# A change to a kernel

A Trainium2 kernel in raw Bass. Each change is traced through the code before it is run; then its result is given, and at the end why.

## The inputs

From the reference program:

~~~python
kernel_name = 'mk_dlrm_tower_d1_rec_r8_1ddd2b'
~~~

The reference program's inputs, by name, type and shape:

~~~text
dense_ctx: float32 [512, 16]
ids: int32 [512, 39]
tbl_0: float32 [1000, 16]
tbl_1: float32 [1250, 16]
tbl_2: float32 [1250, 16]
tbl_3: float32 [12500, 16]
tbl_4: float32 [125000, 16]
tbl_5: float32 [12500, 16]
tbl_6: float32 [1250, 16]
tbl_7: float32 [125000, 16]
tbl_8: float32 [1250, 16]
tbl_9: float32 [12500, 16]
tbl_10: float32 [1000, 16]
tbl_11: float32 [12500, 16]
tbl_12: float32 [1250, 16]
tbl_13: float32 [12500, 16]
tbl_14: float32 [1250, 16]
tbl_15: float32 [12500, 16]
tbl_16: float32 [125000, 16]
tbl_17: float32 [12500, 16]
tbl_18: float32 [125000, 16]
tbl_19: float32 [12500, 16]
tbl_20: float32 [125000, 16]
tbl_21: float32 [1000, 16]
tbl_22: float32 [12500, 16]
tbl_23: float32 [12500, 16]
tbl_24: float32 [1250, 16]
tbl_25: float32 [1000, 16]
tbl_26: float32 [125000, 16]
tbl_27: float32 [1250, 16]
tbl_28: float32 [125000, 16]
tbl_29: float32 [12500, 16]
tbl_30: float32 [1000, 16]
tbl_31: float32 [1250, 16]
tbl_32: float32 [1000, 16]
tbl_33: float32 [1250, 16]
tbl_34: float32 [125000, 16]
tbl_35: float32 [1000, 16]
tbl_36: float32 [1000, 16]
tbl_37: float32 [1250, 16]
tbl_38: float32 [1250, 16]
W_top1: float32 [400, 512]
b_top1: float32 [512]
W_top2: float32 [512, 256]
b_top2: float32 [256]
W_top3: float32 [256, 1]
L0_rec_f0: float32 [1521, 128]
L0_rec_f1: float32 [4992, 128]
L0_rec_f2: float32 [4992, 128]
~~~

## The kernel

This version passes the check below.

~~~python
import concourse.bass as bass
from concourse import mybir
from contextlib import ExitStack
F0, D, MAPS = 39, 16, 128
B, CB, SB = 512, 32, 8
CHUNKS = B // CB
COLS = CB * D
SUBS = CB // SB
BT, PER_BT = 128, 128 // CB
PAIR, PAIRS = 2 * CB, B // (2 * CB)
PARTS = 3
FQ, XQ = (F0 + 3) // 4, 32
FH, XH = 2 * FQ, 2 * XQ
SHIFTS = (F0 + 1) // 2
T0 = (SHIFTS + 2) // 3
T0_ROWS = [min(3, SHIFTS - 3 * t) * F0 for t in range(T0)]
FG = (F0 + 3) // 4
GG = MAPS // 32
H1, H2 = 512, 256
GROUPS = 5
HALVES = SUBS * GROUPS
V_FIELDS = [(8 * i, 8 * i + 4) for i in range(GROUPS)]
A_FIELDS = [(8 * i + 4, min(8 * i + 8, F0)) for i in range(GROUPS)]
LAST_A = A_FIELDS[-1][1] - A_FIELDS[-1][0]
MACS = 1 + 4 * (GROUPS - 1)
TAIL = 5
W1_PIECES = [(0, 4), (4, 8), (8, 10)]
GATHER_AT, GATHER_STEPS = 3, 21
PAIR_AT = (0, 2, 4, 6, 8, 10, 12)
Z0_AT = tuple(h + 1 for h in PAIR_AT)
X1_AT = tuple(h + 2 for h in PAIR_AT)
X1_HI_AT, X1_LO_AT = X1_AT[-1] + 1, X1_AT[-1] + 2
XC_AT = 10
OUT2_AT, H1_AT, H2_AT, Y_AT = range(12, 23), 24, 26, 35
S_START = (3, 9, 5, 5)
SPLIT_AT = (6, 9, 11, 13)
X0_TURN_AT = (14, 16)
SEL_A = 0
SEL_B = SEL_A + 3 * F0
SEL_F = SEL_B + T0 * 3 * F0
SEL_3 = SEL_F + FG * 128
IDB = SEL_3 + F0 + 1
SEL_COLS = IDB + 128
def s_at(k):
    return [[S_START[k % PER_BT] + i + 2 * s for s in range(SUBS)] for i in range(2)]
def mac_count(tile, i, j):
    return MACS * tile + (1 if i == 0 else 1 + 4 * (i - 1) + j + 1)
def group_before(tile, i, back):
    return (tile, i - back) if i >= back else (tile - 1, i - back + GROUPS)
def dlrm_tower(nc, dense_t, ids, table_rows, first_ids, first_table_rows, tables, w0a, w0b, w1, w2, wt1, wt1d,
               wt2, wt3, bt1, bt2, sel, eye_mask, x1_dram, y):
    fp32, bf16, f32r, i32 = mybir.dt.float32, mybir.dt.bfloat16, mybir.dt.float32r, mybir.dt.int32
    ALU, ACT, AX = mybir.AluOpType, mybir.ActivationFunctionType, mybir.AxisListType
    with ExitStack() as ctx:
        def sb(name, shape, dt=fp32):
            return ctx.enter_context(nc.sbuf_tensor(name, shape, dt))
        def bank(name):
            return ctx.enter_context(nc.psum_tensor(name, [128, 512], fp32))
        def sem(name):
            return ctx.enter_context(nc.semaphore(name))
        sel_sb = sb("sel_sb", [128, SEL_COLS], bf16)
        sel_a = sel_sb[:, SEL_A:SEL_A + 3 * F0]
        eye_sb = sb("eye_sb", [128, 128 + SB])
        mask = eye_sb[:, 128:128 + SB]
        w0_sb = sb("w0_sb", [3 * F0, T0, MAPS])
        w1_hi = sb("w1_hi", [128, 4 * FG, MAPS], f32r)
        w1_lo = sb("w1_lo", [128, 4 * FG, MAPS], f32r)
        w2_sb = sb("w2_sb", [128, F0, MAPS])
        wt1_sb = sb("wt1_sb", [128, 3, H1])
        wt1d_sb = sb("wt1d_sb", [D, H1])
        wt2_sb = sb("wt2_sb", [128, H1 // 128, H2])
        wt3_sb = sb("wt3_sb", [128, H2 // 128])
        bt1_sb = sb("bt1_sb", [128, H1 // 128])
        bt2_sb = sb("bt2_sb", [128, H2 // 128])
        dense_sb = sb("dense_sb", [D, B])
        ids_sb = sb("ids_sb", [128, PAIRS, FH], i32)
        table_rows_sb = sb("table_rows_sb", [128, 1, FH], i32)
        ids_now = sb("ids_now", [128, 1, FH], i32)
        first_ids_sb = sb("first_ids_sb", [128, 2, FQ], i32)
        first_table_rows_sb = sb("first_table_rows_sb", [128, 1, FQ], i32)
        e_first = sb("e_first", [128, 2, FQ, D])
        e_sb = sb("e_sb", [128, FH, D])
        e_rest = sb("e_rest", [128, D, FH])
        e_parts = sb("e_parts", [128, D, XH], bf16)
        x0t = sb("x0t", [128, 4, COLS], bf16)
        x0c = sb("x0c", [128, 4, SUBS, F0 + 1])
        a_sb = sb("a_sb", [3 * F0, COLS])
        z0_sb = sb("z0_sb", [3 * F0, 2, COLS])
        z_first = sb("z_first", [3 * F0, T0, COLS])
        w0_raw = sb("w0_raw", [3 * F0, 2, T0, MAPS])
        x1_hi = sb("x1_hi", [128, 2, COLS], f32r)
        x1_lo = sb("x1_lo", [128, 2, COLS], f32r)
        scaled = sb("scaled", [128, 2, GROUPS, 4, MAPS])
        sums = sb("sums", [128, 2, 4, MAPS])
        pace = sb("pace", [128, 1, FH], i32)
        x2t = sb("x2t", [128, 2, SUBS, MAPS])
        diag_sb = sb("diag_sb", [128, 2, SB, F0 + 1])
        s_sb = sb("s_sb", [128, 4 * FG, BT])
        out0 = sb("out0", [128, B])
        out2 = sb("out2", [128, BT])
        h1_sb = sb("h1_sb", [128, H1 // 128, BT])
        h2_sb = sb("h2_sb", [128, H2 // 128, BT])
        y_sb = sb("y_sb", [1, B])
        v_ps = [bank("v_ps0"), bank("v_ps1")]
        a_ps = [bank("a_ps0"), bank("a_ps1")]
        pair_ps = bank("pair_ps")
        x1_ps = bank("x1_ps")
        turn_ps = bank("turn_ps")
        s_ps = bank("s_ps")
        first_banks = [pair_ps, s_ps]
        w1_banks = v_ps + a_ps
        consts_in = sem("consts_in")
        first_ids_in = sem("first_ids_in")
        ids_in = sem("ids_in")
        w0_in = sem("w0_in")
        w1_in = [sem(f"w1_in{p}") for p in range(len(W1_PIECES))]
        late_in = sem("late_in")
        first_ids_moved = sem("first_ids_moved")
        first_in = [sem("first_in0"), sem("first_in1")]
        first_step = sem("first_step")
        first_split = sem("first_split")
        ids_moved = sem("ids_moved")
        e_in = sem("e_in")
        e_step = sem("e_step")
        e_split = sem("e_split")
        turned = sem("turned")
        x0t_ready = sem("x0t_ready")
        x0c_done = sem("x0c_done")
        x0c_ready = sem("x0c_ready")
        w0_ready = sem("w0_ready")
        w1_turned = sem("w1_turned")
        w1_hi_ready = sem("w1_hi_ready")
        w1_lo_ready = sem("w1_lo_ready")
        pads_ready = sem("pads_ready")
        a_done = sem("a_done")
        a_ready = sem("a_ready")
        pair_done = sem("pair_done")
        z0_ready = sem("z0_ready")
        x1_step = sem("x1_step")
        x1_hi_ready = sem("x1_hi_ready")
        x1_lo_ready = sem("x1_lo_ready")
        sum0_done = sem("sum0_done")
        v_done = sem("v_done")
        a_group_done = sem("a_group_done")
        macs = sem("macs")
        scaled_ready = sem("scaled_ready")
        tail_step = sem("tail_step")
        x2t_ready = sem("x2t_ready")
        diag_ready = sem("diag_ready")
        s_done = sem("s_done")
        s_ready = sem("s_ready")
        out2_done = sem("out2_done")
        out2_ready = sem("out2_ready")
        h1_done = sem("h1_done")
        h1_ready = sem("h1_ready")
        h2_done = sem("h2_done")
        h2_ready = sem("h2_ready")
        y_done = sem("y_done")
        y_ready = sem("y_ready")
        y_stored = sem("y_stored")
        def parts_of(e, part):
            return e[:, :, :].rearrange("p d (u r) -> p d u r", u=2)[:, :, :, FQ * part:min(FQ * (part + 1), XQ)]
        LATE = 8
        def exists(t, k):
            return not isinstance(t, int) or 0 <= 4 * t + k < CHUNKS
        def slots(eng, one, first=None):
            one(0, -2)
            if first:
                first()
            for k in range(-1, PER_BT + 1):
                one(0, k)
            with eng.Fori(1, B // BT - 1) as t:
                for k in range(1, PER_BT + 1):
                    one(t, k)
            for k in range(1, PER_BT + 1):
                one(B // BT - 1, k)
            one(B // BT, 1)
        def mlp_step(t, k, h):
            if k == PER_BT:
                return t, h
            if k == 1 and (not isinstance(t, int) or t > 0):
                return t - 1, HALVES + h
            return None, None
        def tile_of(t, k, s):
            return SUBS * 4 * t + SUBS * k + s
        block = ctx.enter_context(nc.Block())
        @block.sync
        def _(sp):
            sp.dma_start(first_ids_sb[:, :, :], first_ids).then_inc(first_ids_in, 16)
            sp.dma_start(first_table_rows_sb[:, :, :], first_table_rows).then_inc(first_ids_in, 16)
            sp.dma_start(sel_sb[:, 0:SEL_F], sel.bitcast(bf16)[:, 0:SEL_F]).then_inc(consts_in, 16)
            sp.dma_start(sel_sb[:, SEL_3:SEL_COLS], sel.bitcast(bf16)[:, SEL_3:SEL_COLS]).then_inc(consts_in, 16)
            sp.dma_start(eye_sb[:, :], eye_mask).then_inc(consts_in, 16)
            for p, (lo, hi) in enumerate(W1_PIECES):
                sp.dma_start(s_sb[:, GG * lo:GG * hi, :], w1[:, GG * lo:GG * hi, :]).then_inc(w1_in[p], 16)
            sp.dma_start(w0_raw[:, 0, :, :], w0a).then_inc(w0_in, 16)
            sp.dma_start(w0_raw[:, 1, :, :], w0b).then_inc(w0_in, 16)
            sp.dma_start(ids_sb[:, :, :], ids).then_inc(ids_in, 16)
            sp.dma_start(table_rows_sb[:, :, :], table_rows).then_inc(ids_in, 16)
            sp.wait_ge(first_in[1], 16 * FQ)
            sp.dma_start(w2_sb[:, :, :], w2).then_inc(late_in, 16)
            sp.dma_start(wt1_sb[:, :, :], wt1).then_inc(late_in, 16)
            sp.dma_start(wt1d_sb[:, :], wt1d).then_inc(late_in, 16)
            sp.dma_start(wt2_sb[:, :, :], wt2).then_inc(late_in, 16)
            sp.dma_start(wt3_sb[:, :], wt3).then_inc(late_in, 16)
            sp.dma_start(bt1_sb[:, :], bt1).then_inc(late_in, 16)
            sp.dma_start(bt2_sb[:, :], bt2).then_inc(late_in, 16)
            sp.dma_start(dense_sb[:, :], dense_t).then_inc(late_in, 16)
            sp.wait_ge(y_ready, B // BT)
            sp.dma_start(y, y_sb[:, :]).then_inc(y_stored, 16)
            sp.wait_ge(y_stored, 16)
        @block.gpsimd
        def _(pool):
            nc.gpsimd.memset(e_sb[:, FH - 1, :], 0.0).then_inc(pads_ready, 1)
            nc.gpsimd.memset(e_first[:, :, FQ - 1, :], 0.0).then_inc(pads_ready, 1)
            nc.gpsimd.memset(parts_of(e_parts, PARTS), 0.0).then_inc(pads_ready, 1)
            nc.gpsimd.memset(x0c[:, :, :, F0:F0 + 1], 1.0).then_inc(pads_ready, 1)
            pool.wait_ge(first_ids_in, 32)
            nc.gpsimd.tensor_tensor(first_ids_sb[:, :, :], first_ids_sb[:, :, :],
                                    first_table_rows_sb[:, :, :].broadcast_to([128, 2, FQ]),
                                    ALU.add).then_inc(first_ids_moved, 1)
            pool.wait_ge(pads_ready, 4)
            pool.wait_ge(first_ids_moved, 1)
            for n in range(2):
                for i in range(FQ):
                    rows = 128 if 3 * FQ + i < F0 else 3 * XQ
                    pool.indirect_dma_start(
                        out=e_first[0:rows, n, i, :], out_offset=None, in_=tables,
                        in_offset=bass.IndirectOffsetOnAxis(ap=first_ids_sb[0:rows, n, i:i + 1], axis=0))\
                        .then_inc(first_in[n], 16)
            pool.wait_ge(ids_in, 32)
            pool.wait_ge(consts_in, 48)
            def gather(pair, step):
                if step == 0:
                    if not isinstance(pair, int) or pair > 1:
                        pool.wait_ge(e_split, pair - 1)
                    nc.gpsimd.tensor_tensor(ids_now[:, :, :], ids_sb[:, bass.ds(pair, 1), :],
                                            table_rows_sb[:, :, :], ALU.add).then_inc(ids_moved, 1)
                    return
                for i in range(FH * (step - 1) // (GATHER_STEPS - 1), FH * step // (GATHER_STEPS - 1)):
                    rows = 128 if FH + i < F0 else XH
                    pool.indirect_dma_start(
                        out=e_sb[0:rows, i, :], out_offset=None, in_=tables,
                        in_offset=bass.IndirectOffsetOnAxis(ap=ids_now[0:rows, 0, i:i + 1], axis=0)).then_inc(e_in, 16)
            def slot(t, k):
                diag_at, copy_at = s_at(k)
                for h in range(HALVES):
                    if k % 2 == 1 and h == GATHER_AT + 1 and exists(t, k + 3):
                        pool.wait_ge(ids_moved, 2 * t + (k + 3) // 2)
                    if h in diag_at and exists(t, k - 1):
                        s = diag_at.index(h)
                        before = tile_of(t, k - 1, s)
                        pool.wait_ge(x0c_ready, 4 * t + k)
                        if not isinstance(t, int) or before >= 2:
                            pool.wait_ge(s_done, before - 1)
                        nc.gpsimd.tensor_tensor(
                            diag_sb[:, s % 2, :, :],
                            x0c[:, (k - 1) % 4, s:s + 1, :].broadcast_to([128, SB, F0 + 1]),
                            mask.rearrange("p (b a) -> p b a", a=1).broadcast_to([128, SB, F0 + 1]),
                            ALU.mult).then_inc(diag_ready, 1)
                    if k % 2 == 1 and h == GATHER_AT + 1 and exists(t, k + 3):
                        nc.gpsimd.tensor_tensor(pace[:, :, :], table_rows_sb[:, :, :], table_rows_sb[:, :, :],
                                                ALU.add)
                    if k % 2 == 1 and h >= GATHER_AT and exists(t, k + 3):
                        gather(2 * t + (k + 3) // 2, h - GATHER_AT)
                    step = h + HALVES - GATHER_AT
                    if k % 2 == 0 and k > -2 and step < GATHER_STEPS and exists(t, k + 2):
                        gather(2 * t + (k + 2) // 2, step)
            slots(pool, slot)
        @block.scalar
        def _(act):
            def turn_out(n):
                act.wait_ge(turned, n + 1)
                nc.scalar.activation(x0t[:, n, :].rearrange("p (s d b) -> p d s b", s=SUBS, d=D),
                                     turn_ps[:, :].rearrange("p (d s b) -> p d s b", d=D, s=SUBS),
                                     ACT.Copy).then_inc(x0t_ready, 1)
            def round_w1(p):
                lo, hi = W1_PIECES[p]
                for r in range(4):
                    act.wait_ge(w1_turned, 4 * p + r + 1)
                    nc.scalar.activation(w1_hi[:, 4 * lo + r:4 * hi:4, :],
                                         w1_banks[r][:, 0:(hi - lo) * MAPS].rearrange("p (i m) -> p i m", m=MAPS),
                                         ACT.Copy).then_inc(w1_hi_ready, 1)
            round_w1(0)
            round_w1(1)
            turn_out(0)
            def slot(t, k):
                diag_at, copy_at = s_at(k)
                for h in range(HALVES):
                    tile, step = mlp_step(t, k, h)
                    if h in copy_at and exists(t, k - 1):
                        s = copy_at.index(h)
                        act.wait_ge(s_done, tile_of(t, k - 1, s) + 1)
                        at = (k - 1) % PER_BT * CB + s * SB
                        nc.scalar.activation(s_sb[:, 0:F0 + 1, at:at + SB].rearrange("p f b -> p b f"),
                                             s_ps[:, 0:SB * (F0 + 1)].rearrange("p (b f) -> p b f", b=SB),
                                             ACT.Copy).then_inc(s_ready, 1)
                    if h == XC_AT + 1 and exists(t, k + 1):
                        act.wait_ge(x0c_done, 4 * t + k + 2)
                        if not isinstance(t, int) or 4 * t + k + 1 >= 4:
                            act.wait_ge(diag_ready, tile_of(t, k - 2, 0))
                            act.wait_ge(x2t_ready, tile_of(t, k - 2, 0))
                        nc.scalar.activation(x0c[:, (k + 1) % 4, :, 0:F0],
                                             turn_ps[:, 0:SUBS * F0].rearrange("p (s f) -> p s f", s=SUBS),
                                             ACT.Copy).then_inc(x0c_ready, 1)
                    if h == X1_HI_AT and exists(t, k + 1):
                        act.wait_ge(x1_step, T0 * (4 * t + k + 2))
                        nc.scalar.activation(x1_hi[:, (k + 1) % 2, :], x1_ps[:, :], ACT.Copy).then_inc(x1_hi_ready, 1)
                    if k % 2 == 0 and k > -2 and h - 1 in X0_TURN_AT and exists(t, k + 2):
                        part = X0_TURN_AT.index(h - 1)
                        act.wait_ge(turned, 4 * t + k + 2 + part + 1)
                        for q in range(2):
                            last = nc.scalar.activation(
                                x0t[:, (k + 2 + q) % 4, :].rearrange("p (s d b) -> p d s b", s=SUBS, d=D)
                                [:, D // 2 * part:D // 2 * (part + 1), :, :],
                                turn_ps[:, :].rearrange("p (d q s b) -> p d q s b", d=D // 2, q=2, s=SUBS)
                                [:, :, q, :, :], ACT.Copy)
                        last.then_inc(x0t_ready, 1)
                    if h == HALVES - 1 and k == -1:
                        turn_out(1)
                    if h == HALVES - 1 and exists(t, k + 2):
                        act.wait_ge(a_done, 4 * t + k + 3)
                        nc.scalar.activation(a_sb[:, :], pair_ps[0:3 * F0, :], ACT.Copy).then_inc(a_ready, 1)
                    if step == OUT2_AT[-1] + 1:
                        act.wait_ge(out2_done, tile + 1)
                        nc.scalar.activation(out2[:, :], s_ps[:, 0:BT], ACT.Copy).then_inc(out2_ready, 1)
                    if step == H1_AT + 1:
                        act.wait_ge(late_in, 16 * LATE)
                        act.wait_ge(h1_done, tile + 1)
                        for m in range(H1 // 128):
                            last = nc.scalar.activation(h1_sb[:, m, :], turn_ps[:, m * BT:(m + 1) * BT], ACT.Relu,
                                                        bias=bt1_sb[:, m:m + 1])
                        last.then_inc(h1_ready, 1)
                    if step == H2_AT + 1:
                        act.wait_ge(h2_done, tile + 1)
                        for m in range(H2 // 128):
                            last = nc.scalar.activation(h2_sb[:, m, :], s_ps[:, m * BT:(m + 1) * BT], ACT.Relu,
                                                        bias=bt2_sb[:, m:m + 1])
                        last.then_inc(h2_ready, 1)
                    if step == Y_AT + 1:
                        act.wait_ge(y_done, tile + 1)
                        row = tile * BT if isinstance(t, int) else act.snap(tile * BT)
                        nc.scalar.activation(y_sb[:, bass.ds(row, BT)], turn_ps[0:1, 0:BT],
                                             ACT.Copy).then_inc(y_ready, 1)
                    if exists(t, k):
                        s, i = h // GROUPS, h % GROUPS
                        n = HALVES * k + h
                        lo, hi = A_FIELDS[i]
                        if h == 0:
                            act.wait_ge(x0c_ready, 4 * t + k + 1)
                        if i == 0 and (not isinstance(t, int) or tile_of(t, k, s) >= 2):
                            act.wait_ge(x2t_ready, tile_of(t, k, s) - 1)
                        act.wait_ge(a_group_done, HALVES * 4 * t + n + 1)
                        for j in range(hi - lo):
                            last = nc.scalar.activation(scaled[:, s % 2, i, j, :],
                                                        a_ps[n % 2][:, j * MAPS:(j + 1) * MAPS], ACT.Copy,
                                                        scale=x0c[:, k % 4, s, lo + j:lo + j + 1])
                        last.then_inc(scaled_ready, 1)
            slots(act, slot, lambda: round_w1(2))
        @block.vector
        def _(dve):
            def split(step, whole, rest, part, step_done, before, split_done):
                if step == 0:
                    nc.vector.tensor_copy(part(0), whole).then_inc(step_done, 1)
                    dve.wait_ge(step_done, before + 1)
                if step == 1:
                    nc.vector.tensor_tensor(rest, whole, part(0), ALU.subtract).then_inc(step_done, 1)
                    dve.wait_ge(step_done, before + 2)
                if step == 2:
                    nc.vector.tensor_copy(part(1), rest).then_inc(step_done, 1)
                    dve.wait_ge(step_done, before + 3)
                if step == 3:
                    nc.vector.tensor_tensor(part(2), rest, part(1), ALU.subtract).then_inc(split_done, 1)
            def split_first(n):
                dve.wait_ge(first_in[n], 16 * FQ)
                for step in range(4):
                    split(step, e_first[:, n, :, :].rearrange("p i d -> p d i"), e_rest[:, :, FQ * n:FQ * (n + 1)],
                          lambda part: parts_of(e_parts, part)[:, :, n, :], first_step, 3 * n, first_split)
            def split_pair(pair, step):
                if step == 0:
                    dve.wait_ge(e_in, 16 * FH * pair)
                    dve.wait_ge(turned, 2 * pair)
                split(step, e_sb[:, :, :].rearrange("p (u i) d -> p d u i", u=2),
                      e_rest[:, :, :].rearrange("p d (u i) -> p d u i", u=2),
                      lambda part: parts_of(e_parts, part), e_step, 3 * (pair - 1), e_split)
            def low_w1(p):
                lo, hi = W1_PIECES[p]
                for r in range(4):
                    dve.wait_ge(w1_hi_ready, 4 * p + r + 1)
                    nc.vector.tensor_tensor(w1_lo[:, 4 * lo + r:4 * hi:4, :],
                                            w1_banks[r][:, 0:(hi - lo) * MAPS].rearrange("p (i m) -> p i m", m=MAPS),
                                            w1_hi[:, 4 * lo + r:4 * hi:4, :].bitcast(fp32),
                                            ALU.subtract).then_inc(w1_lo_ready, 1)
            low_w1(0)
            low_w1(1)
            dve.wait_ge(pads_ready, 4)
            split_first(0)
            dve.wait_ge(w0_in, 32)
            nc.vector.tensor_tensor(w0_sb[:, :, :], w0_raw[:, 0, :, :], w0_raw[:, 1, :, :],
                                    ALU.add).then_inc(w0_ready, 1)
            def sum_tile(t, k, s, step):
                tile = tile_of(t, k, s)
                part, acc = scaled[:, s % 2, :, :, :], sums[:, s % 2, :, :]
                if step == 0:
                    dve.wait_ge(scaled_ready, GROUPS * tile + 4)
                    nc.vector.tensor_tensor(part[:, 0:2, :, :], part[:, 0:2, :, :], part[:, 2:4, :, :],
                                            ALU.add).then_inc(tail_step, 1)
                if step == 1:
                    dve.wait_ge(tail_step, TAIL * tile + 1)
                    nc.vector.tensor_tensor(part[:, 0, :, :], part[:, 0, :, :], part[:, 1, :, :],
                                            ALU.add).then_inc(tail_step, 1)
                    dve.wait_ge(scaled_ready, GROUPS * tile + GROUPS)
                    dve.wait_ge(macs, mac_count(tile, GROUPS - 1, 3))
                    nc.vector.tensor_tensor(acc[:, 0:LAST_A, :], acc[:, 0:LAST_A, :],
                                            part[:, GROUPS - 1, 0:LAST_A, :], ALU.add).then_inc(tail_step, 1)
                if step == 2:
                    dve.wait_ge(tail_step, TAIL * tile + 3)
                    nc.vector.tensor_tensor(acc, acc, part[:, 0, :, :], ALU.add).then_inc(tail_step, 1)
                if step == 3:
                    dve.wait_ge(tail_step, TAIL * tile + 4)
                    nc.vector.tensor_tensor(acc[:, 0:2, :], acc[:, 0:2, :], acc[:, 2:4, :],
                                            ALU.add).then_inc(tail_step, 1)
                if step == 4:
                    dve.wait_ge(tail_step, TAIL * tile + 5)
                    if not isinstance(t, int) or 4 * t + k >= 2:
                        dve.wait_ge(s_done, tile - 2 * SUBS + 1)
                    nc.vector.tensor_tensor(x2t[:, k % 2, s, :], acc[:, 0, :], acc[:, 1, :],
                                            ALU.add).then_inc(x2t_ready, 1)
            def slot(t, k):
                for h in range(HALVES):
                    s, i = h // GROUPS, h % GROUPS
                    before = (k, s - 1) if s > 0 else (k - 1, SUBS - 1)
                    if h in Z0_AT and k != -1 and exists(t, k + 1):
                        q = Z0_AT.index(h)
                        rows = T0_ROWS[q]
                        n0 = T0 * 4 * t + T0 * (k + 1) + q
                        dve.wait_ge(pair_done, n0 + 1)
                        dve.wait_ge(x1_step, n0 - 1)
                        nc.vector.tensor_tensor(z0_sb[0:rows, q % 2, :], pair_ps[0:rows, :], a_sb[0:rows, :],
                                                ALU.mult).then_inc(z0_ready, 1)
                    if exists(t, before[0]) and (exists(t, k) or s == 0):
                        sum_tile(t, before[0], before[1], i)
                    if exists(t, k):
                        n = HALVES * k + h
                        tile = tile_of(t, k, s)
                        lo, hi = V_FIELDS[i]
                        if h == 0:
                            dve.wait_ge(x0c_ready, 4 * t + k + 1)
                        dve.wait_ge(v_done, HALVES * 4 * t + n + 1)
                        if i == 0:
                            if not isinstance(t, int) or tile >= 2:
                                dve.wait_ge(x2t_ready, tile - 1)
                            nc.vector.tensor_tensor(
                                sums[:, s % 2, :, :], v_ps[n % 2][:, :].rearrange("p (f m) -> p f m", f=4),
                                x0c[:, k % 4, s, lo:hi].rearrange("p (f a) -> p f a", a=1)
                                .broadcast_to([128, 4, MAPS]), ALU.mult).then_inc(macs, 1)
                        else:
                            for j in range(4):
                                if i == 1 and j == 0:
                                    dve.wait_ge(macs, mac_count(tile, 0, 0))
                                if i > 1 and j in (0, 3):
                                    dve.wait_ge(macs, mac_count(tile, i - 1, 2 if j == 0 else 3))
                                nc.vector.scalar_tensor_tensor(
                                    out=sums[:, s % 2, j, :], in0=v_ps[n % 2][:, j * MAPS:(j + 1) * MAPS],
                                    scalar=x0c[:, k % 4, s, lo + j:lo + j + 1], in1=sums[:, s % 2, j, :],
                                    op0=ALU.mult, op1=ALU.add).then_inc(macs, 1)
                    if h == X1_LO_AT and exists(t, k + 1):
                        dve.wait_ge(x1_hi_ready, 4 * t + k + 2)
                        nc.vector.tensor_tensor(x1_lo[:, (k + 1) % 2, :], x1_ps[:, :],
                                                x1_hi[:, (k + 1) % 2, :].bitcast(fp32),
                                                ALU.subtract).then_inc(x1_lo_ready, 1)
                        at = (4 * t + k + 1) * CB
                        nc.vector.tensor_reduce(
                            out0[:, bass.ds(at, CB)].rearrange("p (s b) -> p s b", s=SUBS),
                            x1_ps[:, :].rearrange("p (s d b) -> p s b d", s=SUBS, d=D),
                            axis=AX.X, op=ALU.add).then_inc(sum0_done, 1)
                    if k % 2 == 0 and k > -2 and h in SPLIT_AT and exists(t, k + 2):
                        split_pair(2 * t + (k + 2) // 2, SPLIT_AT.index(h))
            def first_pairs():
                dve.wait_ge(w0_ready, 1)
                dve.wait_ge(a_ready, 1)
                for i, rows in enumerate(T0_ROWS):
                    dve.wait_ge(pair_done, i + 1)
                    nc.vector.tensor_tensor(z_first[0:rows, i, :], first_banks[i % 2][0:rows, :],
                                            a_sb[0:rows, :], ALU.mult).then_inc(z0_ready, 1)
                split_first(1)
                low_w1(2)
            slots(dve, slot, first_pairs)
        @block.tensor
        def _(pe):
            pe.wait_ge(consts_in, 48)
            def turn_first(n):
                pe.wait_ge(first_split, n + 1)
                if n > 0:
                    pe.wait_ge(x0t_ready, n)
                    pe.wait_ge(x0c_ready, 1)
                for d in range(D):
                    for q in range(4):
                        rows = slice(XQ * q, XQ * (q + 1))
                        mm = nc.tensor.matmul(turn_ps[rows, CB * d:CB * (d + 1)],
                                              e_parts[rows, d, XQ * n:XQ * (n + 1)],
                                              sel_sb[rows, IDB + XQ * q:IDB + XQ * (q + 1)], start=True, stop=True)
                mm.then_inc(turned, 1)
            def turn_w1(p):
                lo, hi = W1_PIECES[p]
                pe.wait_ge(w1_in[p], 16)
                raw = s_sb[:, GG * lo:GG * hi, :].rearrange("p (i j) m -> p i j m", j=GG)
                for r in range(4):
                    if p > 0:
                        pe.wait_ge(w1_lo_ready, 4 * (p - 1) + r + 1)
                    rows = slice(32 * r, 32 * r + 32)
                    for j in range(GG):
                        mm = nc.tensor.matmul(w1_banks[r][32 * j:32 * j + 32, 0:(hi - lo) * MAPS]
                                              .rearrange("p (i m) -> p i m", m=MAPS),
                                              eye_sb[rows, 32 * r:32 * r + 32], raw[rows, :, j, :],
                                              start=True, stop=True)
                    mm.then_inc(w1_turned, 1)
            turn_w1(0)
            turn_w1(1)
            turn_first(0)
            def x0t_events(t, k):
                return 1 if isinstance(t, int) and 4 * t + k == 0 else 4 * t + 2 * (k // 2 + 1)
            def wait_x0_turned(t, k):
                pairs = 2 * t + (k + 1) // 2 + 1
                pe.wait_ge(x0t_ready, 2 * (pairs if not isinstance(t, int) else min(pairs, PAIRS)))
            def group(acc, t, k, s, fields):
                lo, hi = fields
                cols = slice(128 * s, 128 * s + 128)
                to = acc[:, 0:(hi - lo) * MAPS]
                high, low = x1_hi[:, k % 2, cols], x1_lo[:, k % 2, cols]
                w_high = w1_hi[:, lo:hi, :].rearrange("g f m -> g (f m)")
                w_low = w1_lo[:, lo:hi, :].rearrange("g f m -> g (f m)")
                nc.tensor.matmul(to, high, w_high, start=True, stop=False)
                nc.tensor.matmul(to, high, w_low, start=False, stop=False)
                return nc.tensor.matmul(to, low, w_high, start=False, stop=True)
            def slot(t, k):
                diag_at, copy_at = s_at(k)
                for h in range(HALVES):
                    tile, step = mlp_step(t, k, h)
                    turns_x0 = k % 2 == 0 and k > -2 and h in X0_TURN_AT and exists(t, k + 2)
                    if turns_x0:
                        if h == X0_TURN_AT[0]:
                            pe.wait_ge(e_split, 2 * t + (k + 2) // 2)
                            pe.wait_ge(x0c_ready, 4 * t + k + 2)
                        else:
                            pe.wait_ge(x0t_ready, 4 * t + k + 3)
                    if k == -1 and h == HALVES - 2:
                        turn_first(1)
                    if h in X1_AT and k != -1 and exists(t, k + 1):
                        q = X1_AT.index(h)
                        rows = T0_ROWS[q]
                        pe.wait_ge(z0_ready, T0 * 4 * t + T0 * (k + 1) + q + 1)
                        if q == 0:
                            pe.wait_ge(sum0_done, 4 * t + k + 1)
                        nc.tensor.matmul(x1_ps[:, :], w0_sb[0:rows, q, :], z0_sb[0:rows, q % 2, :],
                                         start=(q == 0), stop=(q == T0 - 1)).then_inc(x1_step, 1)
                    if h == XC_AT and exists(t, k + 1):
                        pe.wait_ge(x0t_ready, x0t_events(t, k + 1))
                        if k != -1:
                            wait_x0_turned(t, k)
                        if tile is not None and k == 1:
                            pe.wait_ge(h1_ready, tile + 1)
                        if k == 2 and (not isinstance(t, int) or t > 0):
                            pe.wait_ge(y_ready, t)
                        for s in range(SUBS):
                            mm = nc.tensor.matmul(turn_ps[:, F0 * s:F0 * (s + 1)],
                                                  x0t[:, (k + 1) % 4, 128 * s:128 * s + 128],
                                                  sel_sb[:, SEL_3:SEL_3 + F0], start=True, stop=True)
                        mm.then_inc(x0c_done, 1)
                    if h == HALVES - 1 and exists(t, k + 2):
                        pe.wait_ge(x0t_ready, x0t_events(t, k + 2))
                        nc.tensor.matmul(pair_ps[0:3 * F0, :], sel_a, x0t[:, (k + 2) % 4, :],
                                         start=True, stop=True).then_inc(a_done, 1)
                    if step is not None and step in OUT2_AT:
                        q = OUT2_AT.index(step)
                        if q == 0:
                            pe.wait_ge(late_in, 16 * LATE)
                            pe.wait_ge(s_ready, tile_of(t, PER_BT, 0))
                        for f in range(F0 * q // len(OUT2_AT), F0 * (q + 1) // len(OUT2_AT)):
                            mm = nc.tensor.matmul(s_ps[:, 0:BT], w2_sb[:, f, :], s_sb[:, f, :],
                                                  start=(f == 0), stop=(f == F0 - 1))
                        if f == F0 - 1:
                            mm.then_inc(out2_done, 1)
                    if step == H1_AT:
                        pe.wait_ge(out2_ready, tile + 1)
                        pe.wait_ge(sum0_done, 4 * tile + 4)
                        wait_x0_turned(t, k)
                        for m in range(H1 // 128):
                            cols = slice(m * 128, (m + 1) * 128)
                            to = turn_ps[:, m * BT:(m + 1) * BT]
                            nc.tensor.matmul(to, wt1_sb[:, 0, cols], out0[:, bass.ds(tile * BT, BT)],
                                             start=True, stop=False)
                            nc.tensor.matmul(to, wt1_sb[:, 1, cols], s_sb[:, F0, :], start=False, stop=False)
                            nc.tensor.matmul(to, wt1_sb[:, 2, cols], out2[:, :], start=False, stop=False)
                            mm = nc.tensor.matmul(to, wt1d_sb[:, cols], dense_sb[:, bass.ds(tile * BT, BT)],
                                                  start=False, stop=True)
                        mm.then_inc(h1_done, 1)
                    if step == H2_AT:
                        pe.wait_ge(h1_ready, tile + 1)
                        for m in range(H2 // 128):
                            for q in range(H1 // 128):
                                mm = nc.tensor.matmul(s_ps[:, m * BT:(m + 1) * BT], wt2_sb[:, q, m * 128:(m + 1) * 128],
                                                      h1_sb[:, q, :], start=(q == 0), stop=(q == H1 // 128 - 1))
                        mm.then_inc(h2_done, 1)
                    if step == Y_AT:
                        pe.wait_ge(h2_ready, tile + 1)
                        if exists(t, k + 1):
                            pe.wait_ge(x0c_ready, 4 * t + k + 2)
                        for q in range(H2 // 128):
                            mm = nc.tensor.matmul(turn_ps[0:1, 0:BT], wt3_sb[:, q:q + 1], h2_sb[:, q, :],
                                                  start=(q == 0), stop=(q == H2 // 128 - 1))
                        mm.then_inc(y_done, 1)
                    if exists(t, k):
                        s, i = h // GROUPS, h % GROUPS
                        n = HALVES * k + h
                        if isinstance(t, int) and t == 0 and k == 0 and s == 0:
                            piece = [p for p, (lo, hi) in enumerate(W1_PIECES) if 2 * i + 2 <= hi][0]
                            pe.wait_ge(w1_lo_ready, 4 * piece + 4)
                        if h == 0:
                            pe.wait_ge(x1_lo_ready, 4 * t + k + 1)
                        if not isinstance(t, int) or HALVES * 4 * t + n >= 2:
                            at, last = group_before(tile_of(t, k, s), i, 2)
                            pe.wait_ge(macs, mac_count(at, last, 3))
                        group(v_ps[n % 2], t, k, s, V_FIELDS[i]).then_inc(v_done, 1)
                        if not isinstance(t, int) or HALVES * 4 * t + n >= 2:
                            pe.wait_ge(scaled_ready, HALVES * 4 * t + n - 1)
                        group(a_ps[n % 2], t, k, s, A_FIELDS[i]).then_inc(a_group_done, 1)
                    if h in PAIR_AT and k != -1 and exists(t, k + 1):
                        q = PAIR_AT.index(h)
                        rows = T0_ROWS[q]
                        if q == 0:
                            pe.wait_ge(a_ready, 4 * t + k + 2)
                        else:
                            pe.wait_ge(z0_ready, T0 * 4 * t + T0 * (k + 1) + q)
                        nc.tensor.matmul(pair_ps[0:rows, :],
                                         sel_sb[:, SEL_B + 3 * F0 * q:SEL_B + 3 * F0 * q + rows],
                                         x0t[:, (k + 1) % 4, :], start=True, stop=True).then_inc(pair_done, 1)
                    if turns_x0:
                        part = X0_TURN_AT.index(h)
                        for d in range(D // 2):
                            for half in range(2):
                                rows = slice(XH * half, XH * (half + 1))
                                mm = nc.tensor.matmul(turn_ps[rows, PAIR * d:PAIR * (d + 1)],
                                                      e_parts[rows, D // 2 * part + d, :],
                                                      sel_sb[rows, IDB + XH * half:IDB + XH * half + PAIR],
                                                      start=True, stop=True)
                        mm.then_inc(turned, 1)
                    if h in diag_at and exists(t, k - 1):
                        s = diag_at.index(h)
                        before = tile_of(t, k - 1, s)
                        if s == 0 and tile is not None and k == 1:
                            pe.wait_ge(h2_ready, tile + 1)
                        pe.wait_ge(diag_ready, before + 1)
                        pe.wait_ge(x2t_ready, before + 1)
                        if not isinstance(t, int) or before > 0:
                            pe.wait_ge(s_ready, before)
                        nc.tensor.matmul(s_ps[:, 0:SB * (F0 + 1)], x2t[:, (k - 1) % 2, s, :],
                                         diag_sb[:, s % 2, :, :].rearrange("p b f -> p (b f)"),
                                         start=True, stop=True).then_inc(s_done, 1)
            def first_pairs():
                def select(i):
                    if i >= 2:
                        pe.wait_ge(z0_ready, i - 1)
                    nc.tensor.matmul(first_banks[i % 2][0:T0_ROWS[i], :],
                                     sel_sb[:, SEL_B + 3 * F0 * i:SEL_B + 3 * F0 * i + T0_ROWS[i]],
                                     x0t[:, 0, :], start=True, stop=True).then_inc(pair_done, 1)
                pe.wait_ge(a_ready, 1)
                for i in range(2):
                    select(i)
                pe.wait_ge(w0_ready, 1)
                for i, rows in enumerate(T0_ROWS):
                    if i + 2 < T0:
                        select(i + 2)
                    pe.wait_ge(z0_ready, i + 1)
                    nc.tensor.matmul(x1_ps[:, :], w0_sb[0:rows, i, :], z_first[0:rows, i, :],
                                     start=(i == 0), stop=(i == T0 - 1)).then_inc(x1_step, 1)
                turn_w1(2)
            slots(pe, slot, first_pairs)
def constants():
    import numpy as np
    one = 0x3F80
    sel = np.zeros((128, SEL_COLS), np.uint16)
    f = np.arange(F0)
    for part in range(PARTS):
        row = f // FQ * XQ + part * FQ + f % FQ
        for s in range(3):
            sel[row, SEL_A + s * F0 + f] = one
        for s in range(SHIFTS):
            sel[row[(f + s) % F0], SEL_B + s * F0 + f] = one
        for field in range(F0):
            sel[row[field], SEL_F + 32 * field:SEL_F + 32 * (field + 1)] = one
        sel[row, SEL_3 + f] = one
    sel[np.arange(128), IDB + np.arange(128)] = one
    eye_mask = np.zeros((128, 128 + SB), np.float32)
    eye_mask[np.arange(128), np.arange(128)] = 1
    eye_mask[np.arange(128), 128 + np.arange(128) % SB] = 1
    return sel, eye_mask
def kernel(dense_ctx, ids, W_top1, b_top1, W_top2, b_top2, W_top3, L0_rec_f0, L0_rec_f1, L0_rec_f2, **tables):
    import numpy as np
    import concourse.bacc as bacc
    from concourse.bass_utils import run_bass_kernel_spmd
    sel, eye_mask = constants()
    f = np.arange(F0)
    def pair_rows(w, mirrored):
        out = np.zeros((3 * F0, T0, MAPS), np.float32)
        for s in range(1 if mirrored else 0, SHIFTS):
            g = (f + s) % F0
            out[s % 3 * F0 + f, s // 3] = w[g * F0 + f if mirrored else f * F0 + g]
        return out
    f0, f1, f2 = (np.asarray(a) for a in (L0_rec_f0, L0_rec_f1, L0_rec_f2))
    padded = np.zeros((4 * FG, MAPS, MAPS), np.float32)
    padded[0:F0] = f1.reshape(F0, MAPS, MAPS)
    def by_groups(a, groups):
        a = np.concatenate([a, np.zeros((len(a), 4 * FQ - F0), np.int32)], axis=1)
        a = a.reshape(-1, 128 // groups, groups, 4 * FQ // groups)
        return a.transpose(2, 1, 0, 3).reshape(128, -1, 4 * FQ // groups)
    sizes = [len(tables[f"tbl_{i}"]) for i in range(F0)]
    table_rows = np.tile(np.array([sum(sizes[:i]) for i in range(F0)], np.int32), (PAIR, 1))
    all_ids = np.asarray(ids)
    arrays = {
        "dense_t": np.asarray(dense_ctx).T,
        "ids_in": by_groups(all_ids, 2),
        "table_rows": by_groups(table_rows, 2),
        "first_ids": by_groups(all_ids[0:PAIR], 4),
        "first_table_rows": by_groups(table_rows[0:CB], 4),
        "tables": np.concatenate([np.asarray(tables[f"tbl_{i}"]) for i in range(F0)]),
        "w0a": pair_rows(f0, False),
        "w0b": pair_rows(f0, True),
        "w1": padded.reshape(FG, 4, GG, 32, MAPS).transpose(1, 3, 0, 2, 4).reshape(128, FG * GG, MAPS),
        "w2": f2.reshape(F0, MAPS, MAPS).transpose(1, 0, 2),
        "wt1": np.asarray(W_top1)[0:3 * MAPS].reshape(3, MAPS, H1).transpose(1, 0, 2),
        "wt1d": np.asarray(W_top1)[3 * MAPS:],
        "wt2": np.asarray(W_top2).reshape(H1 // 128, 128, H2).transpose(1, 0, 2),
        "wt3": np.asarray(W_top3).reshape(H2 // 128, 128).T,
        "bt1": np.asarray(b_top1).reshape(H1 // 128, 128).T,
        "bt2": np.asarray(b_top2).reshape(H2 // 128, 128).T,
        "sel": sel,
        "eye_mask": eye_mask,
    }
    arrays = {"in_" + n: np.ascontiguousarray(a) for n, a in arrays.items()}
    nc = bacc.Bacc("TRN2", target_bir_lowering=False, num_devices=1)
    a = {n: nc.dram_tensor(n, x.shape, mybir.dt.from_np(x.dtype), kind="ExternalInput").ap() for n, x in arrays.items()}
    y = nc.dram_tensor("out_y", (1, B), mybir.dt.float32, kind="ExternalOutput").ap()
    x1_dram = nc.dram_tensor("x1_dram", (2, MAPS, COLS), mybir.dt.float32, kind="Internal").ap()
    dlrm_tower(nc, a["in_dense_t"], a["in_ids_in"], a["in_table_rows"], a["in_first_ids"],
               a["in_first_table_rows"], a["in_tables"], a["in_w0a"], a["in_w0b"],
               a["in_w1"], a["in_w2"], a["in_wt1"], a["in_wt1d"], a["in_wt2"], a["in_wt3"], a["in_bt1"], a["in_bt2"],
               a["in_sel"], a["in_eye_mask"], x1_dram, y)
    r = run_bass_kernel_spmd(nc, [arrays], core_ids=[0])
    return r.results[0]["out_y"].reshape(B, 1)
~~~

## The check

Each version is built for the chip and then run in the instruction-level simulator with its race detector on. The run must end, and the outputs must be finite and agree with the reference within bounds. A version can fail by a data race, a semaphore race, a deadlock, NaN or inf, wrong values, a read of memory that it has not written, or a refusal by the build. The simulator fills memory that was never written with NaN and refuses most reads of bytes that still belong to an earlier tile.

## Change 1, to the kernel above

~~~diff
--- before.py
+++ after.py
@@ -23,7 +23,8 @@
 A_FIELDS = [(8 * i + 4, min(8 * i + 8, F0)) for i in range(GROUPS)]
 LAST_A = A_FIELDS[-1][1] - A_FIELDS[-1][0]
 MACS = 1 + 4 * (GROUPS - 1)
-TAIL = 5
+TAIL = 3
+FOLD_AT = 1
 W1_PIECES = [(0, 4), (4, 8), (8, 10)]
 GATHER_AT, GATHER_STEPS = 3, 21
 PAIR_AT = (0, 2, 4, 6, 8, 10, 12)
@@ -144,6 +145,8 @@
         a_group_done = sem("a_group_done")
         macs = sem("macs")
         scaled_ready = sem("scaled_ready")
+        halved = [sem("halved0"), sem("halved1")]
+        folded = [sem("folded0"), sem("folded1")]
         tail_step = sem("tail_step")
         x2t_ready = sem("x2t_ready")
         diag_ready = sem("diag_ready")
@@ -181,6 +184,8 @@
             if k == 1 and (not isinstance(t, int) or t > 0):
                 return t - 1, HALVES + h
             return None, None
+        def adds_of(t, k, s):
+            return 16 * SUBS // 2 * 4 * t + 16 * (SUBS // 2 * k + s // 2 + 1)
         def tile_of(t, k, s):
             return SUBS * 4 * t + SUBS * k + s
         block = ctx.enter_context(nc.Block())
@@ -242,6 +247,28 @@
                     pool.indirect_dma_start(
                         out=e_sb[0:rows, i, :], out_offset=None, in_=tables,
                         in_offset=bass.IndirectOffsetOnAxis(ap=ids_now[0:rows, 0, i:i + 1], axis=0)).then_inc(e_in, 16)
+            def keep_pace():
+                nc.gpsimd.tensor_tensor(pace[0:1, :, 0:2], table_rows_sb[0:1, :, 0:2], table_rows_sb[0:1, :, 0:2],
+                                        ALU.add)
+            def sum_scaled(t, k, h):
+                s, i = h // GROUPS, h % GROUPS
+                if i == GROUPS - 1 and exists(t, k):
+                    pool.wait_ge(scaled_ready, HALVES * 4 * t + HALVES * k + h)
+                    keep_pace()
+                    part = scaled[:, s % 2, :, :, :]
+                    pool.dma_start(part[:, 0:2, :, :].rearrange("p g f m -> p (g f m)"),
+                                   part[:, 2:4, :, :].rearrange("p g f m -> p (g f m)"),
+                                   accum_op=ALU.add).then_inc(halved[s % 2], 16)
+                before = (k, s - 1) if s > 0 else (k - 1, SUBS - 1)
+                if i == FOLD_AT and exists(t, before[0]) and (exists(t, k) or s == 0):
+                    tile, buf = tile_of(t, before[0], before[1]), before[1] % 2
+                    part = scaled[:, buf, :, :, :]
+                    pool.wait_ge(halved[buf], adds_of(t, before[0], before[1]))
+                    pool.wait_ge(scaled_ready, GROUPS * tile + GROUPS)
+                    keep_pace()
+                    pool.dma_start(part[:, 0, 0:LAST_A, :].rearrange("p f m -> p (f m)"),
+                                   part[:, GROUPS - 1, 0:LAST_A, :].rearrange("p f m -> p (f m)"),
+                                   accum_op=ALU.add).then_inc(folded[buf], 16)
             def slot(t, k):
                 diag_at, copy_at = s_at(k)
                 for h in range(HALVES):
@@ -258,6 +285,7 @@
                             x0c[:, (k - 1) % 4, s:s + 1, :].broadcast_to([128, SB, F0 + 1]),
                             mask.rearrange("p (b a) -> p b a", a=1).broadcast_to([128, SB, F0 + 1]),
                             ALU.mult).then_inc(diag_ready, 1)
+                    sum_scaled(t, k, h)
                     if k % 2 == 1 and h == GATHER_AT + 1 and exists(t, k + 3):
                         nc.gpsimd.tensor_tensor(pace[:, :, :], table_rows_sb[:, :, :], table_rows_sb[:, :, :],
                                                 ALU.add)
@@ -401,27 +429,19 @@
             def sum_tile(t, k, s, step):
                 tile = tile_of(t, k, s)
                 part, acc = scaled[:, s % 2, :, :, :], sums[:, s % 2, :, :]
-                if step == 0:
-                    dve.wait_ge(scaled_ready, GROUPS * tile + 4)
-                    nc.vector.tensor_tensor(part[:, 0:2, :, :], part[:, 0:2, :, :], part[:, 2:4, :, :],
-                                            ALU.add).then_inc(tail_step, 1)
-                if step == 1:
+                if step == 2:
+                    dve.wait_ge(halved[s % 2], adds_of(t, k, s))
+                    dve.wait_ge(macs, mac_count(tile, GROUPS - 1, 3))
+                    nc.vector.tensor_tensor(acc, acc, part[:, 1, :, :], ALU.add).then_inc(tail_step, 1)
+                if step == 3:
+                    dve.wait_ge(folded[s % 2], adds_of(t, k, s))
                     dve.wait_ge(tail_step, TAIL * tile + 1)
-                    nc.vector.tensor_tensor(part[:, 0, :, :], part[:, 0, :, :], part[:, 1, :, :],
-                                            ALU.add).then_inc(tail_step, 1)
-                    dve.wait_ge(scaled_ready, GROUPS * tile + GROUPS)
-                    dve.wait_ge(macs, mac_count(tile, GROUPS - 1, 3))
-                    nc.vector.tensor_tensor(acc[:, 0:LAST_A, :], acc[:, 0:LAST_A, :],
-                                            part[:, GROUPS - 1, 0:LAST_A, :], ALU.add).then_inc(tail_step, 1)
-                if step == 2:
-                    dve.wait_ge(tail_step, TAIL * tile + 3)
                     nc.vector.tensor_tensor(acc, acc, part[:, 0, :, :], ALU.add).then_inc(tail_step, 1)
-                if step == 3:
-                    dve.wait_ge(tail_step, TAIL * tile + 4)
+                if step == 4:
+                    dve.wait_ge(tail_step, TAIL * tile + 2)
                     nc.vector.tensor_tensor(acc[:, 0:2, :], acc[:, 0:2, :], acc[:, 2:4, :],
                                             ALU.add).then_inc(tail_step, 1)
-                if step == 4:
-                    dve.wait_ge(tail_step, TAIL * tile + 5)
+                    dve.wait_ge(tail_step, TAIL * tile + 3)
                     if not isinstance(t, int) or 4 * t + k >= 2:
                         dve.wait_ge(s_done, tile - 2 * SUBS + 1)
                     nc.vector.tensor_tensor(x2t[:, k % 2, s, :], acc[:, 0, :], acc[:, 1, :],
~~~

### Trace

1. Hunks in order.
- Constants: `TAIL` goes from 5 to 3 and `FOLD_AT = 1` is new.
- Semaphores: `halved[0..1]` and `folded[0..1]` are new.
- `adds_of(t, k, s)` is a new target value for those four.
- Pool gains `keep_pace` (a small write to `pace`) and `sum_scaled`, which issues two accumulating DMAs inside `scaled`.
- Pool `slot` calls `sum_scaled(t, k, h)` after the diagonal work and before the old `pace` write and the gathers.
- Vector `sum_tile` loses its steps 0 and 1. Steps 2, 3 and 4 now touch `sums`, `scaled[...,1]`, `scaled[...,0]` and `x2t`. Two `scaled_ready` waits go, and the `macs` wait moves to step 2.

2. Operand legality. `scaled` is [128, 2, 5, 4, 128] fp32. `part[:, 0:2]` and `part[:, 2:4]` are each 2·4·128 = 1024 contiguous elements, 4096 bytes per partition. The flattening "p (g f m)" keeps partitions in dim 0. The fold uses `part[:, 0, 0:LAST_A, :]`, where LAST_A = 39 − 36 = 3, so 384 contiguous elements on both sides. The Trainium skill's DMA page ties accumulation during DMA to the GpSimd queue; `pool.dma_start(..., accum_op=ALU.add)` is on that queue, SBUF to SBUF, with no cast. Each destination element is named once, and 128 partitions give few descriptors. Nothing here is illegal by the printed rules.

3. The arithmetic. The first DMA makes part0 += part2 and part1 += part3. The second makes part0[0:3] += part4[0:3]. Vector then does acc += part1 and acc += part0, next acc[0:2] += acc[2:4], and last x2t = acc0 + acc1. Old total: groups 0 to 3, three fields of group 4, and the V sums. The new total has the same terms, each once. Field 3 of group 4 was never written, and neither the DMA nor Vector reads it.

4. Count of `adds_of`. With SUBS = 4 it is 128t + 16·(2k + s//2 + 1).
- Tile 0 (s=0): 16 on `halved[0]`. Tile 1: 16 on `halved[1]`. Tile 2: 32 on `halved[0]`.
- Middle, t=1, k=4, s=1: 128 + 16·9 = 272. Its tile number is 16 + 16 + 1 = 33, the 17th odd tile, and 17·16 = 272.
- Last, t=3, k=3, s=3: 384 + 128 = 512. There are 32 odd tiles, so 512 increments. Exact.

5. Which slots issue? The first DMA needs i == 4 and `exists(t, k)`: 16 chunks of 4 tiles, 64 DMAs. The fold runs at i = 1 for `before`. At k=0, s=0 `before` is (−1, 3), which does not exist. At t=3, k=4, s=0 it is (3, 3), chunk 15, which exists; at s=1 it is (4, 0), chunk 16, which does not. In `one(4, 1)`, `before` starts at chunk 16 and nothing is issued. 64 folds, matching Vector's condition, which has the same form.

6. Does the first DMA read groups that have landed? It waits for `HALVES * 4 * t + HALVES * k + h`. For tile 0, h = 4, so value 4: groups 0 to 3 have incremented, and group 4 may still be in writing. The DMA touches groups 0 to 3 only. For t=1, k=2, h=14 it is 80+40+14 = 134; that tile number is 26 and 26·5+4 = 134. Correct.

7. Does the fold overlap the first DMA on part0? An accumulate reads its destination and writes later, as the skill's DMA page warns, and queue order does not help. The code has `pool.wait_ge(halved[buf], adds_of(...))` before the fold, a full count, plus `scaled_ready` at `GROUPS * tile + GROUPS` for group 4. At step 2 Vector reads only `part[:, 1, :, :]` while the fold may be in flight in part0 and part4, so the bytes are disjoint. At step 3 it waits for `folded` before reading part0.

8. Reuse of the `scaled` buffer. Scalar writes tile n's group 0 after `x2t_ready` ≥ n−1, meaning tile n−2 is summed. That tile's x2t follows `tail_step` ≥ 3·tile+3. Step 3 had waited for +1, which closes the read of part1, and step 4 waits for +2, which closes the read of part0. The `folded` wait covers the fold's read of part4, and `halved` the read of parts 2 and 3. All accesses of tile n−2 are thus behind that increment, though Vector's direct `scaled_ready` waits are gone.

9. Counts on `tail_step`: steps 2, 3 and 4 give one increment each, 3 per tile, equal to TAIL. Waits +1, +2, +3 are each reached by an instruction already issued. `macs` at `mac_count(tile, 4, 3)` is 17·tile + 17, all MACs, so step 2's read of `acc` is closed.

10. Can a partial count of two DMAs meet one wait? For `halved[0]`, tile 2's DMA is issued at h=14, after Pool's own wait at h=6 for tile 0's 16. For `folded[0]`, tile 2's fold at h=16 comes after `scaled_ready` ≥ 15, Scalar wrote tile 2 only after `x2t_ready` ≥ 1, and that came after Vector's wait for `folded[0]` ≥ 16. At most one DMA is in flight per semaphore.

11. Deadlock, since Pool is now tied to Scalar's pace. At slot h Pool waits for Scalar groups up to h−1 and its own DMA from two slots earlier. Vector at i=2 needs the DMA issued at the previous i=4; at i=3 it needs the fold issued at i=1. Both point back in slot order. The diagonal is issued before `sum_scaled` in the same slot, so the tensor engine's `diag_ready` is not held by it. Gathers for pair 1 end at k=0, h=3, before Pool's first new wait at h=4, and Vector wants `e_in` at h=6. For pair 2, `e_split` ≥ 1 at k=1, h=3 comes from k=0, h=13. No edge points forward. After the loop, chunk 15's fold at k=4, h=1 needs `scaled_ready` 320, which is 64·5.

12. `pace`. `keep_pace` writes `pace[0:1, :, 0:2]`, and at k odd, h=4 (for example k=1) the full `pace` write follows directly with no wait. Does this break? Both are written by the Pool queue; partition 0 belongs to Q7 core 0 in both, and a core takes instructions one after another. Nobody reads `pace`, and its source `table_rows_sb` is loaded under `ids_in` ≥ 32 and only read. The remaining doubt is how the detector treats an unwaited same-queue overwrite; the skill's ordering warning concerns partitions of a different core.

13. `diag_sb`, `x0c` and the PSUM waits are untouched. Waits that relied on `x2t_ready` still get Scalar's completion through `folded`, behind Pool's `scaled_ready` wait.

14. Weighing. Counts, bytes and order agree at first, middle and last trips. The riskiest access is the fold's read-modify-write of part0, closed by `pool.wait_ge(halved[buf], adds_of(...))` ahead of it and `dve.wait_ge(folded[s % 2], ...)` behind it. The unwaited `pace` overwrite is the leftover doubt, as a data race. The forecast is a pass.

Verdict before the run: it passes the check (chance of passing: 80 in 100).

### Result

The version failed with a data race.

~~~text
RaceCondition: Single-core race (core 0)
WRITE(pace) without proper synchronization with prior op WRITE(pace) which is Pool instruction #32, but this WRITE is only synchronized with Pool instructions through #31.
Prior Instruction I-150 :  PL TensorTensor wait:S[ids_moved]>=1 out=[dt.int32@pace_set:[[20, 128], [1, 20]]] in=[dt.int32@table_rows_sb_set:[[20, 128], [1, 20]], dt.int32@table_rows_sb_set:[[20, 128], [1, 20]]] op=AluOpType.add 
Current Instruction I-212 :  PL TensorTensor wait:S[scaled_ready]>=4 out=[dt.int32@pace_set:[[20, 1], [1, 2]]] in=[dt.int32@table_rows_sb_set:[[20, 1], [1, 2]], dt.int32@table_rows_sb_set:[[20, 1], [1, 2]]] op=AluOpType.add 
~~~

## Why change 1 failed

Another version passed the same check. Against the failing version:

~~~diff
--- before.py
+++ after.py
@@ -93,7 +93,7 @@
         x1_lo = sb("x1_lo", [128, 2, COLS], f32r)
         scaled = sb("scaled", [128, 2, GROUPS, 4, MAPS])
         sums = sb("sums", [128, 2, 4, MAPS])
-        pace = sb("pace", [128, 1, FH], i32)
+        pace = sb("pace", [128, 2, FH], i32)
         x2t = sb("x2t", [128, 2, SUBS, MAPS])
         diag_sb = sb("diag_sb", [128, 2, SB, F0 + 1])
         s_sb = sb("s_sb", [128, 4 * FG, BT])
@@ -147,6 +147,7 @@
         scaled_ready = sem("scaled_ready")
         halved = [sem("halved0"), sem("halved1")]
         folded = [sem("folded0"), sem("folded1")]
+        paced = sem("paced")
         tail_step = sem("tail_step")
         x2t_ready = sem("x2t_ready")
         diag_ready = sem("diag_ready")
@@ -247,14 +248,16 @@
                     pool.indirect_dma_start(
                         out=e_sb[0:rows, i, :], out_offset=None, in_=tables,
                         in_offset=bass.IndirectOffsetOnAxis(ap=ids_now[0:rows, 0, i:i + 1], axis=0)).then_inc(e_in, 16)
-            def keep_pace():
-                nc.gpsimd.tensor_tensor(pace[0:1, :, 0:2], table_rows_sb[0:1, :, 0:2], table_rows_sb[0:1, :, 0:2],
-                                        ALU.add)
+            def keep_pace(before):
+                if not isinstance(before, int) or before > 0:
+                    pool.wait_ge(paced, before)
+                nc.gpsimd.tensor_tensor(pace[0:1, 1:2, 0:2], table_rows_sb[0:1, :, 0:2], table_rows_sb[0:1, :, 0:2],
+                                        ALU.add).then_inc(paced, 1)
             def sum_scaled(t, k, h):
                 s, i = h // GROUPS, h % GROUPS
                 if i == GROUPS - 1 and exists(t, k):
                     pool.wait_ge(scaled_ready, HALVES * 4 * t + HALVES * k + h)
-                    keep_pace()
+                    keep_pace(2 * tile_of(t, k, s))
                     part = scaled[:, s % 2, :, :, :]
                     pool.dma_start(part[:, 0:2, :, :].rearrange("p g f m -> p (g f m)"),
                                    part[:, 2:4, :, :].rearrange("p g f m -> p (g f m)"),
@@ -265,7 +268,7 @@
                     part = scaled[:, buf, :, :, :]
                     pool.wait_ge(halved[buf], adds_of(t, before[0], before[1]))
                     pool.wait_ge(scaled_ready, GROUPS * tile + GROUPS)
-                    keep_pace()
+                    keep_pace(2 * tile + 1)
                     pool.dma_start(part[:, 0, 0:LAST_A, :].rearrange("p f m -> p (f m)"),
                                    part[:, GROUPS - 1, 0:LAST_A, :].rearrange("p f m -> p (f m)"),
                                    accum_op=ALU.add).then_inc(folded[buf], 16)
@@ -287,7 +290,7 @@
                             ALU.mult).then_inc(diag_ready, 1)
                     sum_scaled(t, k, h)
                     if k % 2 == 1 and h == GATHER_AT + 1 and exists(t, k + 3):
-                        nc.gpsimd.tensor_tensor(pace[:, :, :], table_rows_sb[:, :, :], table_rows_sb[:, :, :],
+                        nc.gpsimd.tensor_tensor(pace[:, 0:1, :], table_rows_sb[:, :, :], table_rows_sb[:, :, :],
                                                 ALU.add)
                     if k % 2 == 1 and h >= GATHER_AT and exists(t, k + 3):
                         gather(2 * t + (k + 3) // 2, h - GATHER_AT)
~~~

The rule comes from the message: the checker wants an overwrite by Pool to be behind a wait that covers Pool's earlier write, although both are on one queue.

I-150 is the full `pace[:, :, :]` write at t=0, k=−1, h=4. Its wait `ids_moved` ≥ 1 covers the `ids_now` add issued at h=3, which by this order is Pool #31; the `pace` write itself is #32 and carries no increment. At k=0, h=4 `sum_scaled` waits for `scaled_ready` ≥ 4, which is Scalar's progress and says nothing of #32. `keep_pace` then writes `pace[0:1, :, 0:2]`, inside I-150's bytes.

In the passing kernel the only `pace` writes are the full ones. Before each, Pool waits for the `ids_moved` of an add issued after the previous `pace` write.

The repair gives `pace` a second row, so the two kinds of write no longer overlap, and orders the small writes among themselves with `paced`. The targets 2·tile and 2·tile+1 match the issue order.

On a chip this pair does no harm: both operands start at partition 0, so core 0 makes both writes to the shared bytes, taking instructions one after another, and nothing reads `pace`. For the chip's results the repair satisfies the checker; it cures no wrong value.

The trace in hindsight. Step 12 went wrong. It saw the unwaited overwrite, then closed on "a core takes instructions one after another" and "Nobody reads `pace`", and step 14 ranked it as a "leftover doubt". Those facts answer for the chip, not for a race detector that judges by waits.

Step 12 also looked at the later order only, small write then full write at k=1. The first meeting is the reverse: full at k=−1, h=4, small at k=0, h=4. It never asked what ordered the full writes in the passing kernel. The line `pool.wait_ge(ids_moved, 2 * t + (k + 3) // 2)`, placed before each one, shows that a semaphore was used even within Pool's queue, and that the new writes lack one.

The counts recomputed hold: 272 and 512 in step 4, 134 in step 6, 17·tile + 17 in step 9, 320 in step 11. The trace named no second fault, and the passing version keeps the DMA scheme of steps 3 to 11 unchanged.

When a change adds a Pool write to a scratch buffer that Pool already writes, find for every overlapping pair a wait on an increment by the earlier write or by a later Pool compute instruction (not a DMA), or an explicit drain between the two; that nobody reads the buffer does not satisfy the race detector.
